# A change to a kernel

A Trainium2 kernel in raw Bass. Each change is traced through the code before it is run; then its result is given, and at the end why.

## The inputs

From the reference program:

~~~python
kernel_name = 'mk_gps_d2_gnn_r16_1d46fa'
~~~

The reference program's inputs, by name, type and shape:

~~~text
x: float32 [3125, 256]
src: int32 [100000]
dst: int32 [100000]
L0_gnn_W_ae: float32 [256, 512]
L0_gnn_b_ae: float32 [512]
L0_gnn_W1: float32 [512, 512]
L0_gnn_b1: float32 [512]
L0_gnn_W2: float32 [512, 256]
L0_gnn_b2: float32 [256]
L0_mix_Wq: float32 [256, 256]
L0_mix_Wkv: float32 [512, 256]
L0_mix_Wproj: float32 [256, 256]
L0_mix_bproj: float32 [256]
L0_ffn_W_gat: float32 [256, 16]
L0_ffn_att_src: float32 [4, 4]
L0_ffn_att_dst: float32 [4, 4]
L0_ffn_b_gat: float32 [16]
L0_ffn_ln_gamma: float32 [16]
L0_ffn_ln_beta: float32 [16]
L0_ffn_W1: float32 [4, 256, 512]
L0_ffn_b1: float32 [4, 512]
L0_ffn_W2: float32 [4, 512, 256]
L0_ffn_b2: float32 [4, 256]
L0_ffn_edge_index: int32 [2, 65536]
L1_gnn_W1: float32 [256, 256]
L1_gnn_W2: float32 [256, 256]
L1_mix_Wqkv: float32 [768, 256]
L1_mix_bqkv: float32 [768]
L1_mix_Wproj: float32 [256, 256]
L1_mix_bproj: float32 [256]
L1_mix_temperature: float32 [1, 8, 1, 1]
L1_ffn_Wr: float32 [256, 8]
L1_ffn_br: float32 [8]
L1_ffn_W1: float32 [8, 256, 256]
L1_ffn_b1: float32 [8, 256]
L1_ffn_g1: float32 [8, 256]
L1_ffn_be1: float32 [8, 256]
L1_ffn_m1: float32 [8, 256]
L1_ffn_v1: float32 [8, 256]
L1_ffn_W2: float32 [8, 256, 256]
L1_ffn_b2: float32 [8, 256]
L1_ffn_g2: float32 [8, 256]
L1_ffn_be2: float32 [8, 256]
L1_ffn_m2: float32 [8, 256]
L1_ffn_v2: float32 [8, 256]
L1_ffn_Wo: float32 [8, 256, 256]
L1_ffn_bo: float32 [8, 256]
~~~

## The kernel

This version passes the check below. Parts that the changes do not touch are left out, as marked.

~~~python
from contextlib import ExitStack, contextmanager
import concourse.bass as bass
from concourse import mybir
ALU = mybir.AluOpType
ACT = mybir.ActivationFunctionType
F32 = mybir.dt.float32
F32R = mybir.dt.float32r
# ... lines 8 to 13 stand in the diff
N = 3125
C = 256
T = 25
P = N // T
G = 5
TG = T // G
NG = TG * P
HALVES = ((0, 313), (313, 312))
HID = 512
E = 100000
CHUNKS = 782
# ... lines 25 to 30 stand in the diff
LN_EPS = 1e-5
ROUND = 12582912.0
WIDE = 128 * T
EXPERTS0 = 4
# ... lines 35 to 37 left out
OWN = N // 125
SLOTS = 128
LISTROWS = ELIST // SLOTS + 125 + 1
LIST2 = LISTROWS * SLOTS
OWNERS = 125
SORT_PER_TILE = 4
SORT_PER_GROUP = 14
KEYS1 = OWN + 1
# ... lines 46 to 48 left out
ACCS = 20
# ... lines 50 to 52 left out
X = DH + 1
def graph_kernel(nc, a, out):
    with ExitStack() as top:
        part_sems = []
        def sem(name):
            part_sems.append(nc.alloc_semaphore(name=name))
            return part_sems[-1]
# ... lines 60 to 67 left out
        ps = top.enter_context(nc.psum_tensor("ps", [128, 8, 512], F32))
        psflat = ps[:].rearrange("p b n -> p (b n)")
        adjacency = dram("adjacency", (T, 128, N))
        ranges_dram = dram("ranges_dram", (OWNERS, 2))
# ... lines 72 to 93 left out
        class Steps:
# ... lines 95 to 110 left out
            def loop(self, count, each):
                before = self.base + self.n
                with self.eng.Fori(0, count) as i:
                    self.base, self.n = i * each + before, 0
                    yield i
                    assert self.n == each, self.n
                self.base, self.n = count * each + before, 0
        def alone(eng, signal, value):
            eng.wait_ge(signal, value)
            eng.sem_inc(waits_met, 1)
# ... lines 121 to 147 left out
        class Places:
            def __init__(self, tag, nkeys, key, scans, places, q):
                self.key, self.scans, self.places = key, scans, places
                self.masks = [q(f"{tag}_mask{i}", [128, EW], I16) for i in range(2)]
# ... lines 152 to 162 left out
            def count(self, step, first, pairs):
                with step.loop(pairs, 2) as pair:
                    for i in range(2):
                        k = ds(pair * 2 + (first + i), 1)
                        step.late(nc.vector.tensor_scalar(self.junk[i][:], self.key[:], iota_k[:, k], None, ALU.is_equal,
# ... lines 168 to 173 left out
            def offsets(self, dve, step, bank, padded=None):
# ... lines 175 to 180 left out
                else:
                    step(nc.vector.tensor_scalar(padded[:], self.cnt[:], SLOTS / 2 - 0.5, 1.0 / SLOTS, ALU.add, ALU.mult))
                    step(nc.vector.tensor_scalar(padded[:], padded[:], ROUND, ROUND, ALU.add, ALU.subtract))
                    step(nc.vector.tensor_scalar(padded[:], padded[:], float(SLOTS), None, ALU.mult))
                step(nc.vector.tensor_tensor_scan(self.first[:], padded[:], padded[:], 0.0, ALU.add, ALU.max))
                step(nc.vector.tensor_tensor(self.first[:], self.first[:], padded[:], ALU.subtract))
                step(nc.vector.tensor_tensor(self.offs[:], ps[:, bank, 0:self.nkeys], self.first[:], ALU.add))
            def place(self, step, k):
                for i in range(2):
                    step.late(nc.vector.tensor_scalar(self.masks[i][:], self.key[:], iota_k[:, ds(k + i, 1)], None,
                                                      ALU.is_equal), 1)
# ... lines 192 to 200 left out
        def scatter_to(pool, start, stop, idx, val, idx_buf, val_buf, dst, limit, staged, scattered):
            def group(g):
# ... lines 203 to 210 left out
            if start == 0:
                group(0)
                start = 1
            with pool.Fori(start, stop) as g:
                alone(pool, scattered, g * 512)
                group(g)
            pool.wait_ge(scattered, stop * 512)
        with ExitStack() as phase:
            def s(name, shape, dt=F32):
# ... lines 220 to 230 stand in the diff
                def q(name, shape, dt=F32):
                    return prep.enter_context(nc.sbuf_tensor(name, shape, dt))
                src_i = q("src_i", [128, CHUNKS_PAD], I32)
                dst_i = q("dst_i", [128, CHUNKS_PAD], I32)
                srcf = q("srcf", [128, CHUNKS_PAD])
                dstf = q("dstf", [128, CHUNKS_PAD])
                src_hi = q("src_hi", [128, CHUNKS_PAD])
                dst_hi = q("dst_hi", [128, CHUNKS_PAD])
                neg_hi = q("neg_hi", [128, CHUNKS_PAD])
                chunk_max = q("chunk_max", [128, CHUNKS_PAD])
                chunk_nmin = q("chunk_nmin", [128, CHUNKS_PAD])
                chunk_iota = q("chunk_iota", [128, CHUNKS_PAD])
                touched = q("touched", [128, CHUNKS_PAD])
                work = q("work", [128, CHUNKS_PAD])
# ... lines 245 to 248 left out
                ranges_f = q("ranges_f", [1, OWNERS, 2])
                runs_sum = q("runs_sum", [1, OWNERS])
                runs_row = q("runs_row", [1, OWNERS])
# ... lines 252 to 273 left out
                def _(sp):
# ... lines 275 to 289 left out
                    sp.dma_start(ranges_dram, rng[0:OWNERS, :]).then_inc(range_out, 16)
# ... lines 291 to 293 left out
                    sp.wait_ge(filled, 48 + 16 * -(-LISTROWS // 128))
                @block.gpsimd
                def _(pool):
                    def iota(out, pattern, base, mult):
# ... lines 298 to 305 stand in the diff
                    nc.gpsimd.memset(tri[:], 1.0).then_inc(made, 1)
                    nc.gpsimd.memset(loop_blocks[:], 0.0).then_inc(made, 1)
                    iota(fill[:], [[0, EW]], DROPPED, 0)
                    iota(fill2[:], [[0, 672]], 31, 0)
                    nc.gpsimd.memset(no_sums[:], 0.0).then_inc(made, 1)
# ... lines 311 to 317 stand in the diff
                    nc.gpsimd.partition_all_reduce(chunk_max[:], dst_hi[:], 128, RMAX).then_inc(reduced, 1)
                    nc.gpsimd.partition_all_reduce(chunk_nmin[:], neg_hi[:], 128, RMAX).then_inc(reduced, 1)
                @block.tensor
                def _(pe):
# ... lines 322 to 324 left out
                def _(dve):
                    step = Steps(dve, dve_step)
                    def quotient(out, in_, d):
                        step(nc.vector.tensor_scalar(out, in_, -(d // 2), 1.0 / d, ALU.add, ALU.mult))
                        step(nc.vector.tensor_scalar(out, out, ROUND, ROUND, ALU.add, ALU.subtract))
                    dve.wait_ge(landed, 64)
                    dve.wait_ge(made, 13)
                    step(nc.vector.memset(own_ident[:], 0.0))
                    for k in range(TG):
                        own_cols = slice(k * OWN, (k + 1) * OWN)
                        step(nc.vector.tensor_copy(own_ident[:, k, own_cols], ident[:, own_cols]))
                    step(nc.vector.tensor_scalar(srcf[:], src_i[:], float(N - 1), None, ALU.min))
                    step(nc.vector.tensor_copy(dstf[:], dst_i[:]))
                    quotient(src_hi[:], srcf[:], P)
                    quotient(dst_hi[:], dstf[:], OWN)
                    step(nc.vector.tensor_scalar(neg_hi[:], dst_hi[:], -1.0, None, ALU.mult))
# ... lines 341 to 348 stand in the diff
                                                        ALU.is_ge, ALU.mult))
                    step(nc.vector.scalar_tensor_tensor(work[:], touched[:], -4096.0, chunk_iota[:],
                                                        ALU.mult, ALU.add))
                    step(nc.vector.tensor_reduce(rng[:, 0:1], work[:], AX.X, ALU.min))
                    step(nc.vector.tensor_scalar(rng[:, 0:1], rng[:, 0:1], 4096.0, float(CHUNKS), ALU.add, ALU.min))
                    step(nc.vector.scalar_tensor_tensor(work[:], chunk_iota[:], 1.0, touched[:], ALU.add, ALU.mult))
                    step(nc.vector.tensor_reduce(last[:], work[:], AX.X, ALU.max))
                    step(nc.vector.tensor_tensor(last[:], last[:], rng[:, 0:1], ALU.subtract))
                    step(nc.vector.tensor_scalar(last[:], last[:], 1.0 / RUN, (RUN - 1) / (2.0 * RUN), ALU.mult, ALU.add))
                    step(nc.vector.tensor_scalar(last[:], last[:], ROUND, ROUND, ALU.add, ALU.subtract))
                    step(nc.vector.tensor_scalar(rng[:, 1:2], last[:], 1.0, None, ALU.max))
                    dve.sem_inc(ranged, 1)
                    step(nc.vector.tensor_scalar(esrc[:], esrc_i[:], float(N - 1), None, ALU.min))
                    step(nc.vector.tensor_scalar(edst[:], edst_i[:], float(DROPPED), None, ALU.min))
                    quotient(emajor[:], edst[:], OWN)
                    step(nc.vector.scalar_tensor_tensor(ekey[:], emajor[:], float(-OWN), edst[:], ALU.mult, ALU.add))
                    step(nc.vector.tensor_scalar(emajor[:], edst[:], float(N), 64.0, ALU.is_ge, ALU.mult))
# ... lines 366 to 368 left out
                    sort1.begin(step, float(ELIST + 1))
# ... lines 370 to 377 left out
                    step(nc.vector.tensor_copy(runs_row[:], ranges_f[:, :, 1]))
                    step(nc.vector.tensor_tensor_scan(runs_sum[:], runs_row[:], runs_row[:], 0.0, ALU.add, ALU.max))
                    step(nc.vector.tensor_tensor(ranges_row[:, :, 2], runs_sum[:], runs_row[:], ALU.subtract))
                    step(nc.vector.tensor_copy(ranges_row[:, :, 3], runs_sum[:]))
# ... lines 382 to 390 stand in the diff
                val_buf = q("val_buf1", [128, 32], I32)
                deg_sqrt = q("deg_sqrt", [P, T])
                deg_most = q("deg_most", [128, 1])
                deg_all = q("deg_all", [128, 1])
# ... lines 395 to 402 stand in the diff
                staged = sem("stage1")
                scattered = sem("scatter1")
                parts_summed = sem("degree_summed")
                deg_ready = sem("deg_ready")
                sqrt_ready = sem("sqrt_ready")
                SUM_BANK = (0, 2, 4, 0, 2)
# ... lines 409 to 414 left out
                def ranges_of(engine, group):
                    why = "the ranges were clamped when they were made"
                    _, values = nc.values_load_multi_w_load_instructions(
                        ranges_row[0:1, ds(group, 1), :].rearrange("a g n -> a (g n)"), engines=[engine], min_val=0,
                        max_val=OWNERS * CHUNKS)
                    return (nc.s_assert_within(values[0], 0, CHUNKS, skip_runtime_bounds_check_because=why),
                            nc.s_assert_within(values[1], 1, CHUNKS // RUN + 1, skip_runtime_bounds_check_because=why),
                            values[2],
                            nc.s_assert_within(values[3], 1, OWNERS * CHUNKS, skip_runtime_bounds_check_because=why))
                @block.vector
                def _(dve):
                    nc.vector.memset(counts[:], 0.0).then_inc(prepared, 1)
                    nc.vector.memset(hot_src[:], 1.0).then_inc(prepared, 1)
                    dve.wait_ge(prepared, 2)
                    with dve.Fori(0, T) as tile:
# ... lines 430 to 447 stand in the diff
                    dve.wait_ge(sqrt_ready, 1)
                    nc.vector.reciprocal(dinv[:], deg_sqrt[:])
                    nc.vector.memset(deg_most[:], 0.0).then_inc(most_ready, 1)
                    dve.wait_ge(most_ready, 1)
                    nc.vector.tensor_reduce(deg_most[0:P, :], deg_sqrt[:], AX.X, ALU.max).then_inc(most_ready, 1)
                    dve.wait_ge(most_reduced, 1)
# ... lines 454 to 477 stand in the diff
                def _(act):
                    act.wait_ge(prepared, 2)
# ... lines 480 to 493 stand in the diff
                @block.sync
                def _(sp):
                    with sp.Fori(0, T) as tile:
# ... lines 497 to 503 stand in the diff
                    sp.wait_ge(parts_in, 16)
        class Parts:
            def __init__(self, tag, stack):
# ... lines 507 to 511 left out
            def write(self, step, j, t, rows):
# ... lines 513 to 515 left out
                nc.vector.tensor_tensor(self.lo[:, ds(t, 1), :].rearrange("p t c -> p (t c)"), whole, lead.bitcast(F32),
                                        ALU.subtract)
                return nc.vector.tensor_copy(self.hi[:, ds(t, 1), :].rearrange("p t c -> p (t c)"), lead.bitcast(F32))
        def layer_norm(tag, xnT, u=None, parts=None, spill=False, pool_program=None):
            with ExitStack() as phase, nc.Block() as block:
                def s(name, shape, dt=F32):
                    return phase.enter_context(nc.sbuf_tensor(f"{tag}_{name}", shape, dt))
# ... lines 523 to 539 left out
                def _(dve):
# ... lines 541 to 545 left out
                    step(nc.vector.tensor_tensor(diff[:], stats[:, :, 1], stats[:, :, 4], ALU.subtract))
# ... lines 547 to 796 left out
        class SecondSort:
            def __init__(self, stack):
                def q(name, shape, dt=F32):
                    return stack.enter_context(nc.sbuf_tensor(name, shape, dt))
# ... lines 801 to 818 left out
            def begin(self, dve):
# ... lines 820 to 824 left out
                step(nc.vector.tensor_scalar(self.owner[:], self.dsts[:], -(OWN // 2), 1.0 / OWN, ALU.add, ALU.mult))
                step(nc.vector.tensor_scalar(self.owner[:], self.owner[:], ROUND, ROUND, ALU.add, ALU.subtract))
                step(nc.vector.scalar_tensor_tensor(self.dsts[:], self.owner[:], float(-OWN), self.dsts[:],
# ... lines 828 to 831 left out
                self.places.begin(step, float(LIST2 + 1))
            def turn_columns(self, pe):
                nc.tensor.matmul(ps[0:OWNERS, 7, 0:1], self.padded[0:1, 0:OWNERS], ones[0:1, 0:1], start=True, stop=True)
                nc.tensor.matmul(ps[0:OWNERS, 7, 2:3], self.places.first[0:1, 0:OWNERS], ones[0:1, 0:1], start=True,
                                 stop=True).then_inc(self.columns, 1)
            def finish(self, dve):
# ... lines 838 to 842 left out
                step(nc.vector.tensor_scalar(blocks2[0:OWNERS, :], ps[0:OWNERS, 7, 0:1], 1.0 / SLOTS, None, ALU.mult))
                step(nc.vector.tensor_scalar(start2[0:OWNERS, :], ps[0:OWNERS, 7, 2:3], 1.0 / SLOTS, None, ALU.mult))
# ... lines 845 to 847 left out
                step(nc.vector.tensor_scalar(self.most[:], self.most[:], ROUND, ROUND, ALU.add, ALU.subtract))
# ... lines 849 to 859 left out
        with ExitStack() as layer:
# ... lines 861 to 863 left out
            with ExitStack() as conv:
# ... lines 865 to 871 left out
                with ExitStack() as phase, nc.Block() as block:
                    def s(name, shape, dt=F32):
                        return phase.enter_context(nc.sbuf_tensor(name, shape, dt))
# ... lines 875 to 894 left out
                    def _(pe):
                        pe.wait_ge(landed, 80)
                        sort.turn_columns(pe)
                        with pe.Fori(0, G) as g:
                            piece = 0
                            for first, n in HALVES:
                                for m in range(4):
                                    pe.wait_ge(piece_out, g * 16 + (piece + 1))
                                    o = ps[:, piece % 2, 0:n]
                                    cols = slice(m * 128, (m + 1) * 128)
                                    for c in range(2):
                                        nc.tensor.matmul(o, w_ae[:, c, cols], aggT[:, c, ds(g * NG + first, n)],
                                                         start=(c == 0), stop=False)
                                    nc.tensor.matmul(o, b_ae[0:1, cols], sT[0:1, ds(g * NG + first, n)],
                                                     start=False, stop=True).then_inc(piece_done, 1)
                                    piece += 1
                            for half, (first, n) in enumerate(HALVES):
                                for m in range(4):
                                    pe.wait_ge(piece_out, g * 16 + max(piece + 1, 4 * half + 6))
# ... lines 914 to 926 left out
                    def _(act):
                        act.wait_ge(landed, 80)
                        act.sem_inc(piece_out, 2)
                        with act.Fori(0, G) as g:
                            piece = 0
                            for stage in range(2):
                                for first, n in HALVES:
                                    for m in range(4):
# ... lines 935 to 938 left out
                                        else:
                                            ins = nc.scalar.activation(h1T[:, m, first:first + n],
                                                                       ps[:, piece % 2, 0:n], ACT.Sigmoid,
                                                                       bias=b1[:, m:m + 1])
# ... lines 943 to 963 left out
                with ExitStack() as phase, nc.Block() as block:
# ... lines 965 to 994 left out
                    def _(act):
# ... lines 996 to 999 left out
                        def group(g, last):
# ... lines 1001 to 1010 left out
                        with act.Fori(0, G - 1) as g:
                            group(g, False)
                        group(G - 1, True)
                        act.wait_ge(xn_landed, 16)
            with ExitStack() as mix:
# ... lines 1016 to 1019 left out
                with ExitStack() as phase, nc.Block() as block:
                    def s(name, shape, dt=F32):
                        return phase.enter_context(nc.sbuf_tensor(name, shape, dt))
# ... lines 1023 to 1050 left out
                    def _(pool):
# ... lines 1052 to 1055 left out
                        for h in range(4):
                            w = slice(h * DH, (h + 1) * DH)
# ... lines 1058 to 1138 left out
                with ExitStack() as phase, nc.Block() as block:
                    def s(name, shape, dt=F32):
                        return phase.enter_context(nc.sbuf_tensor(name, shape, dt))
# ... lines 1142 to 1183 left out
                    def _(dve):
# ... lines 1185 to 1188 left out
                        with step.loop(G, 8) as g:
# ... lines 1190 to 1200 left out
                            nc.vector.tensor_tensor(x_g, x_g, bproj[:].unsqueeze(1).to_broadcast([P, TG, C]),
# ... lines 1202 to 1210 left out
        with ExitStack() as layer:
            xnT = layer.enter_context(nc.sbuf_tensor("xnT1", [128, 2, N], F32))
            layer_norm("ln1", xnT, pool_program=lambda pool: second_scatter(pool, 15, 16))
            with ExitStack() as phase, nc.Block() as block:
                def s(name, shape, dt=F32):
                    return phase.enter_context(nc.sbuf_tensor(name, shape, dt))
# ... lines 1217 to 1242 left out
                def _(pe):
                    pe.wait_ge(landed, 48)
                    with pe.Fori(0, G) as g:
                        for half, (first, n) in enumerate(HALVES):
                            pe.wait_ge(piece_out, g * 2 + (half + 1))
                            for c in range(2):
                                last = nc.tensor.matmul(ps[0:16, half, 0:n], w_gat[:, c, :],
# ... lines 1250 to 1257 left out
                def _(act):
                    act.sem_inc(piece_out, 2)
                    with act.Fori(0, G) as g:
                        for half, (first, n) in enumerate(HALVES):
                            act.wait_ge(piece_done, g * 2 + (half + 1))
                            nc.scalar.activation(hT[:, first:first + n], ps[0:16, half, 0:n],
                                                 ACT.Copy).then_inc(piece_out, 1)
                @block.vector
                def _(dve):
# ... lines 1267 to 1276 left out
                    for side in range(2):
                        step(nc.vector.tensor_tensor(prod[:], table[:, :, 0:16],
                                                     att[:, side:side + 1, :].to_broadcast([P, T, 16]), ALU.mult))
# ... lines 1280 to 1282 left out
            with ExitStack() as routed:
                sums_got = routed.enter_context(nc.sbuf_tensor("sums_got", [128, OWN, ACCS], F32))
                with ExitStack() as phase, nc.Block() as block:
                    def s(name, shape, dt=F32):
                        return phase.enter_context(nc.sbuf_tensor(name, shape, dt))
# ... lines 1288 to 1311 left out
                    sums = s("gsums", [128, ACCS, SLOTS + 1])
                    sums_out = s("sums_out", [128, SLOTS, ACCS])
                    upto = s("upto", [128, OWN, SLOTS])
                    terms = s("terms", [128, 16, SLOTS])
                    ends = s("ends", [128, OWN])
                    ends_part = s("ends_part", [128, OWN])
                    own_iota = s("own_iota", [128, OWN])
                    end_i = s("end_i", [128, OWN], I32)
# ... lines 1320 to 1332 left out
                    def look_up(dve, step, n, q):
                        step(nc.vector.tensor_tensor(over[:], block_f[:], blocks2[:], ALU.is_ge))
                        step(nc.vector.tensor_tensor(row_f[:], start2[:], block_f[:], ALU.add))
                        step(nc.vector.scalar_tensor_tensor(row_f[:], over[:], float(2 * LISTROWS), row_f[:],
                                                            ALU.mult, ALU.add))
                        step(nc.vector.tensor_scalar(row_i[:], row_f[:], float(LISTROWS - 1), None, ALU.min))
# ... lines 1339 to 1344 left out
                    def sum_up(dve, step, b, q):
                        step(nc.vector.tensor_tensor(over[:], block_g[:], blocks2[:], ALU.is_ge))
                        step(nc.vector.tensor_tensor(row_out_f[:], start2[:], block_g[:], ALU.add))
                        step(nc.vector.scalar_tensor_tensor(row_out_f[:], over[:], float(2 * LISTROWS), row_out_f[:],
# ... lines 1349 to 1351 left out
                        step(nc.vector.tensor_tensor(same[:], place[:, 1:SLOTS + 1], place[:, 0:SLOTS], ALU.is_equal))
                        step(nc.vector.tensor_scalar(head_bias[:], same[:], -1.0, BIG, ALU.add, ALU.mult))
                        step(nc.vector.tensor_scalar(first_edge[:], same[:], -1.0, 1.0, ALU.mult, ALU.add))
                        step(nc.vector.tensor_tensor(
                            upto[:], place[:, 1:SLOTS + 1].unsqueeze(1).to_broadcast([128, OWN, SLOTS]),
                            own_iota[:].unsqueeze(2).to_broadcast([128, OWN, SLOTS]), ALU.is_le))
                        step(nc.vector.tensor_reduce(ends_part[:], upto[:], AX.X, ALU.add))
# ... lines 1359 to 1373 left out
                        step(nc.vector.tensor_tensor(gap[:], peak[:, :, 0:SLOTS], peak[:, :, 1:SLOTS + 1], ALU.subtract))
                        step(nc.vector.tensor_scalar(gap[:], gap[:], 0.0, None, ALU.min))
                        step(nc.vector.tensor_tensor(leaky[:], leaky[:], peak[:, :, 1:SLOTS + 1], ALU.subtract))
# ... lines 1377 to 1379 left out
                        step(nc.vector.tensor_tensor(decay[:], decay[:], same[:].unsqueeze(1).to_broadcast([128, 4, SLOTS]),
                                                     ALU.mult))
                        for h in range(4):
                            step(nc.vector.tensor_tensor(
                                terms[:, 4 * h:4 * h + 4, :],
                                fetched[:, q, :, 4 * h:4 * h + 4].rearrange("p n e -> p e n"),
                                weight_in[:, h:h + 1, :].to_broadcast([128, 4, SLOTS]), ALU.mult))
                        for n in range(ACCS):
                            h = n // 4 if n < 16 else n - 16
                            term = terms[:, n, :] if n < 16 else weight_in[:, h, :]
                            step(nc.vector.tensor_tensor_scan(sums[:, n, 1:SLOTS + 1], decay[:, h, :], term,
                                                              sums[:, n, 0:1], ALU.mult, ALU.add))
                        step(nc.vector.tensor_copy(sums[:, :, 0:1], sums[:, :, SLOTS:SLOTS + 1]))
                        dve.wait_ge(out_stored, b * 16 + 16)
                        step(nc.vector.tensor_copy(row_out_i[:], row_out_f[:]))
                        step(nc.vector.tensor_copy(sums_out[:], sums[:, :, 1:SLOTS + 1].rearrange("p n s -> p s n")))
                        dve.sem_inc(out_ready, 1)
                    @block.vector
                    def _(dve):
                        step = Steps(dve, dve_step)
                        for buf, v in ((block_f, 0.0), (block_g, 0.0), (place, -1.0), (dst_score, 0.0), (peak, -BIG),
                                       (sums, 0.0), (ends, 0.0), (sums_out, 0.0), (row_out_f, float(2 * LISTROWS))):
# ... lines 1402 to 1411 left out
                        step(nc.vector.scalar_tensor_tensor(ends[:], start2[:].to_broadcast([128, OWN]), float(SLOTS), ends[:],
# ... lines 1413 to 1416 left out
                    def _(pool):
                        nc.gpsimd.iota(own_iota[:], [[1, OWN]], base=0, channel_multiplier=0,
# ... lines 1419 to 1446 left out
                        for d in range(OWN):
# ... lines 1448 to 1450 left out
                        pool.wait_ge(ends_got, 16 * OWN)
# ... lines 1452 to 1491 left out
                    def _(pe):
                        with pe.Fori(0, EXPERTS0 // 2) as pair:
                            for i in range(2):
                                alone(pe, w_landed[i], pair * 48 + 48)
                                with pe.Fori(0, G) as g:
                                    run = pair * (2 * G) + g + i * G
                                    piece = 0
                                    for first, n in HALVES:
                                        for m in range(4):
                                            pe.wait_ge(piece_out, run * 8 + (piece + 1))
# ... lines 1502 to 1508 left out
                                    pe.wait_ge(piece_out, run * 8 + 10)
                                    for j in range(TG):
                                        alone(pe, rows_out, run * TG + (j + 1))
# ... lines 1512 to 1520 left out
                    def _(act):
# ... lines 1522 to 1530 left out
                        with act.Fori(0, EXPERTS0) as e:
                            with act.Fori(0, G) as g:
                                piece = 0
                                for first, n in HALVES:
                                    for m in range(4):
                                        alone(act, piece_done, e * (8 * G) + g * 8 + (piece + 1))
                                        nc.scalar.activation(hT[:, m, first:first + n], ps[:, piece % 2, 0:n], ACT.Gelu,
                                                             bias=b1[:, ds(e, 1), m]).then_inc(piece_out, 1)
# ... lines 1539 to 1549 left out
                with ExitStack() as own, nc.Block() as gates_block:
                    def q(name, shape, dt=F32):
                        return own.enter_context(nc.sbuf_tensor(name, shape, dt))
                    affine = q("gat_affine", [128, 3, 16])
                    den = q("g_den", [128, OWN, 4])
                    rden = q("g_rden", [128, OWN, 4])
                    feat = q("g_feat", [128, OWN, 16])
# ... lines 1557 to 1576 left out
                    def _(sp):
# ... lines 1578 to 1581 left out
                        sp.dma_start(gates_dram.rearrange("(p d) e -> p (d e)", d=OWN),
                                     own_gates[0:N // OWN, :, :].rearrange("p d e -> p (d e)")).then_inc(gates_out, 16)
# ... lines 1584 to 1670 left out
        with ExitStack() as layer:
# ... lines 1672 to 1679 left out
                    def s(name, shape, dt=F32):
                        return phase.enter_context(nc.sbuf_tensor(name, shape, dt))
# ... lines 1682 to 1761 left out
            with ExitStack() as mix:
# ... lines 1763 to 1779 left out
                with ExitStack() as phase, nc.Block() as block:
                    def s(name, shape, dt=F32):
                        return phase.enter_context(nc.sbuf_tensor(name, shape, dt))
# ... lines 1783 to 1908 left out
                    def _(act):
# ... lines 1910 to 1923 left out
                        for two in range(HEADS // 2):
                            to = scores_kv[:, two, 0:8 * X].rearrange("p (h k e) -> p h k e", h=2, k=4)
                            sums = ps[:, two, 0:8 * X].rearrange("p (h k e) -> p h k e", h=2, k=4)
                            nc.scalar.activation(to[:, :, 0, :], sums[:, :, 0, :], ACT.Copy, scale=factors[:, 0:1])
                            nc.scalar.activation(to[:, :, 1:4, :], sums[:, :, 1:4, :], ACT.Copy, scale=1.0 / N)
                            for h in range(2):
                                cols = slice((8 + h) * X, (9 + h) * X)
# ... lines 1931 to 1981 left out
                with ExitStack() as phase, nc.Block() as block:
                    def s(name, shape, dt=F32):
                        return phase.enter_context(nc.sbuf_tensor(name, shape, dt))
# ... lines 1985 to 2013 left out
                    def _(pe):
                        def turn(g, i):
# ... lines 2016 to 2019 left out
                            for k in range(4):
                                chunk = four * 4 + k
# ... lines 2022 to 2060 left out
                    def _(dve):
# ... lines 2062 to 2083 left out
                        def group(g, last):
# ... lines 2085 to 2095 left out
                    def s(name, shape, dt=F32):
                        return phase.enter_context(nc.sbuf_tensor(name, shape, dt))
# ... lines 2098 to 2161 left out
        with ExitStack() as layer:
# ... lines 2163 to 2165 left out
            norm_shift = layer.enter_context(nc.sbuf_tensor("norm_shift", [128, 2, EXPERTS1, 2], F32))
            layer_norm("ln3", xnT)
            with ExitStack() as phase, nc.Block() as block:
                def s(name, shape, dt=F32):
                    return phase.enter_context(nc.sbuf_tensor(name, shape, dt))
# ... lines 2171 to 2198 left out
                def _(pe):
                    pe.wait_ge(landed, 16 * LOADS)
                    with pe.Fori(0, G) as g:
                        for half, (first, n) in enumerate(HALVES):
                            pe.wait_ge(piece_out, g * 2 + (half + 1))
# ... lines 2204 to 2213 left out
                def _(act):
# ... lines 2215 to 2218 left out
                    with act.Fori(0, G) as g:
                        for half, (first, n) in enumerate(HALVES):
                            act.wait_ge(piece_done, g * 2 + (half + 1))
                            nc.scalar.activation(logitT[:, first:first + n], ps[0:EXPERTS1, half, 0:n], ACT.Identity,
                                                 bias=br[:, 0:1]).then_inc(piece_out, 1)
# ... lines 2224 to 2254 left out
            with ExitStack() as phase, nc.Block() as block:
                def s(name, shape, dt=F32):
                    return phase.enter_context(nc.sbuf_tensor(name, shape, dt))
# ... lines 2258 to 2286 left out
                def _(pe):
                    pe.sem_inc(w_used, 2)
                    with pe.Fori(0, EXPERTS1 // 2) as pair:
                        for i in range(2):
                            alone(pe, w_landed[i], pair * 48 + 48)
                            with pe.Fori(0, G) as g:
                                run = pair * (2 * G) + g + i * G
                                piece = 0
                                for stage in range(2):
                                    for half, (first, n) in enumerate(HALVES):
                                        for m in range(2):
                                            need = piece + 1 if stage == 0 else max(piece + 1, 2 * half + 4)
                                            pe.wait_ge(piece_out, run * 8 + need)
# ... lines 2300 to 2307 left out
                                for j in range(TG):
                                    pe.wait_ge(piece_out, run * 8 + (8 if (j + 1) * P <= HALVES[0][1] else 10))
                                    pe.wait_ge(rows_out, run * TG + (j + 1))
# ... lines 2311 to 2318 left out
                def _(act):
                    act.sem_inc(piece_out, 2)
                    with act.Fori(0, EXPERTS1) as e:
                        with act.Fori(0, G) as g:
                            piece = 0
                            for stage, hT in enumerate((h1T, h2T)):
                                for first, n in HALVES:
                                    for m in range(2):
                                        alone(act, piece_done, e * (8 * G) + g * 8 + (piece + 1))
                                        nc.scalar.activation(hT[:, m, first:first + n], ps[:, piece % 2, 0:n], ACT.Relu,
                                                             scale=norm_scale[:, stage, ds(e, 1), m],
                                                             bias=norm_shift[:, stage, ds(e, 1), m]).then_inc(piece_out, 1)
# ... lines 2331 to 2379 left out
    return run(nc, [feeds], core_ids=[0]).results[0]["out_0"]
~~~

## The check

Each version is built for the chip and then run in the instruction-level simulator with its race detector on. The run must end, and the outputs must be finite and agree with the reference within bounds. A version can fail by a data race, a semaphore race, a deadlock, NaN or inf, wrong values, a read of memory that it has not written, or a refusal by the build. The simulator fills memory that was never written with NaN and refuses most reads of bytes that still belong to an earlier tile. The race detector takes semaphore waits and drains, with what follows from them, as order. Queue order serves between TensorE's matmuls and transposes, except in the row-tile case below; on another engine it does not order a compute instruction's write after an earlier compute instruction's read, whatever the distance. It also counts as data races, when nothing orders them, two engines on one PSUM bank and 32-partition quadrant, reads included; two matmuls from different row tiles of one tiling mode into one bank and quadrant; and two Pool instructions in which different Q7 cores both read or both write the same 16 partitions, the cores being counted from each operand's start partition. A wait on an engine's compute instruction covers its earlier compute instructions. Most reads of SBUF or PSUM bytes last written under another tensor's name are refused, padding included.

## Change 1, to the kernel above

~~~diff
--- before.py
+++ after.py
@@ -8,6 +8,7 @@
 BF16 = mybir.dt.bfloat16
 I32 = mybir.dt.int32
 I16 = mybir.dt.int16
+F16 = mybir.dt.float16
 AX = mybir.AxisListType
 RMAX = bass.bass_isa.ReduceOp.max
 ds = bass.ds
@@ -25,6 +26,8 @@
 RUN = 4
 CHUNKS_PAD = CHUNKS + RUN
 GW = T * 25
+GH = (GW + 1) // 2
+GROUP_STEP = 640
 HEADS = 8
 DH = C // HEADS
 LEAD = -4096
@@ -220,11 +223,12 @@
                 return phase.enter_context(nc.sbuf_tensor(name, shape, dt))
             pos1 = s("pos1", [128, EW], I32)
             val1 = s("val1", [128, EW], I32)
-            neg_group = s("neg_group", [128, OWNERS])
-            col_iota = s("col_iota", [128, GW], I16)
+            neg_group = s("neg_group", [128, OWNERS + 2])
+            col_iota = s("col_iota", [128, 2 * GH, RUN], F16)
+            half_iota = s("half_iota", [128, 2 * GH, RUN], F16)
             own_ident = s("own_ident", [128, TG, P + 1], BF16)
-            loop_blocks = s("loop_blocks", [128, T - 1 + TG * GW], BF16)
-            src_low = s("src_low", [128, CHUNKS_PAD])
+            loop_blocks = s("loop_blocks", [128, T + TG * GW], BF16)
+            src_low = s("src_low", [128, CHUNKS_PAD], F16)
             edge_key = s("edge_key", [128, CHUNKS_PAD])
             ranges_row = s("ranges_row", [1, OWNERS, 4], I32)
             with ExitStack() as prep, nc.Block() as block:
@@ -298,8 +302,8 @@
                         nc.gpsimd.iota(out, pattern, base=base, channel_multiplier=mult,
                                        allow_small_or_imprecise_dtypes=True).then_inc(made, 1)
                     iota(iota_k[:], [[1, KEYS2]], 0, 0)
-                    iota(neg_group[:], [[-4096, OWNERS]], 0, 0)
-                    iota(col_iota[:], [[1, GW]], 0, 0)
+                    iota(neg_group[:], [[-GROUP_STEP // 2, OWNERS + 2]], 0, 0)
+                    iota(col_iota[:], [[1, 2 * GH], [0, RUN]], 0, 0)
                     iota(chunk_iota[:], [[1, CHUNKS_PAD]], 0, 0)
                     iota(tile_col[:], [[0, 1]], 0, 1)
                     iota(neg_col[:], [[0, 1]], 0, -1)
@@ -311,7 +315,7 @@
                     pool.wait_ge(made, 11)
                     nc.gpsimd.affine_select(out=tri[:], in_=tri[:], compare_op=ALU.is_gt, fill=0.0, base=0,
                                             pattern=[[1, 128]], channel_multiplier=-1).then_inc(made, 1)
-                    eye = loop_blocks[:, T - 1:].rearrange("p (d s) -> p d s", s=T)[:, :, 0]
+                    eye = loop_blocks[:, T - 1:T - 1 + TG * GW].rearrange("p (d s) -> p d s", s=T)[:, :, 0]
                     nc.gpsimd.affine_select(out=eye, in_=eye, compare_op=ALU.not_equal, fill=1.0, base=0,
                                             pattern=[[-1, P]], channel_multiplier=1).then_inc(made, 1)
                     pool.wait_ge(keyed, 1)
@@ -341,8 +345,10 @@
                     dve.sem_inc(keyed, 1)
                     step(nc.vector.scalar_tensor_tensor(src_low[:], src_hi[:], float(-P), srcf[:], ALU.mult, ALU.add))
                     step(nc.vector.scalar_tensor_tensor(edge_key[:], dstf[:], float(T), src_hi[:], ALU.mult, ALU.add))
-                    step(nc.vector.scalar_tensor_tensor(edge_key[:], dst_hi[:], float(4096 - OWN * T), edge_key[:],
+                    step(nc.vector.scalar_tensor_tensor(edge_key[:], dst_hi[:], float(GROUP_STEP - OWN * T), edge_key[:],
                                                         ALU.mult, ALU.add))
+                    step(nc.vector.tensor_scalar(edge_key[:], edge_key[:], 0.5, None, ALU.mult))
+                    step(nc.vector.tensor_scalar(half_iota[:], col_iota[:], 0.5, None, ALU.mult))
                     dve.wait_ge(reduced, 2)
                     step(nc.vector.tensor_scalar(touched[:], chunk_nmin[:], neg_col[:], None, ALU.is_ge))
                     step(nc.vector.scalar_tensor_tensor(touched[:], chunk_max[:], tile_col[:], touched[:],
@@ -382,9 +388,10 @@
             with ExitStack() as build, nc.Block() as block:
                 def q(name, shape, dt=F32):
                     return build.enter_context(nc.sbuf_tensor(name, shape, dt))
-                hot_src = q("hot_src", [128, RUN, P + 1], BF16)
-                hot_key = q("hot_key", [128, RUN, GW], BF16)
-                counts = q("counts", [128, TG, GW])
+                hot_src = q("hot_src", [128, P + 1, RUN], BF16)
+                hot_key = [q(f"hot_key{half}", [128, GH, RUN], BF16) for half in range(2)]
+                key_in = q("key_in", [128, TG, CHUNKS_PAD], F16)
+                counts = q("counts", [128, TG, 2, GH])
                 degree_part = q("degree_part", [T, N])
                 degree_row = q("degree_row", [T, P])
                 idx_buf = q("idx_buf1", [128, 32], I32)
@@ -395,8 +402,10 @@
                 most_ready = sem("deg_most_ready")
                 most_reduced = sem("deg_most_reduced")
                 prepared = sem("counts_zeroed")
-                hot_ready = sem("hot_ready")
-                hot_used = sem("hot_used")
+                key_ready = sem("key_ready")
+                src_ready = sem("hot_src_ready")
+                half_ready = [sem(f"hot_key_ready{half}") for half in range(2)]
+                half_used = [sem(f"hot_key_used{half}") for half in range(2)]
                 group_out = sem("group_out")
                 stored = [sem(f"adj_stored{k}") for k in range(TG)]
                 parts_in = sem("degree_parts")
@@ -430,18 +439,22 @@
                         for k in range(TG):
                             group = tile * TG + k
                             first, runs, before, _ = ranges_of(mybir.EngineType.DVE, group)
+                            alone(dve, key_ready, group + 1)
                             with dve.Fori(0, runs) as i:
-                                for j in range(RUN):
-                                    chunk = nc.s_assert_within(
-                                        first + i * RUN + j, 0, CHUNKS_PAD - 1, skip_runtime_bounds_check_because=(
-                                            "a group's runs end with its last chunk, or a run after the first"))
-                                    n = before + i
-                                    dve.wait_ge(hot_used, n * RUN + (j + 1))
-                                    nc.vector.tensor_scalar(hot_src[:, j, 0:P], col_iota[:, 0:P],
-                                                            src_low[:, ds(chunk, 1)], None, ALU.is_equal)
-                                    nc.vector.tensor_scalar(hot_key[:, j, :], col_iota[:], edge_key[:, ds(chunk, 1)],
-                                                            neg_group[:, ds(group, 1)], ALU.subtract,
-                                                            ALU.is_equal).then_inc(hot_ready, 1)
+                                n = before + i
+                                chunk = nc.s_assert_within(
+                                    first + i * RUN, 0, CHUNKS_PAD - RUN, skip_runtime_bounds_check_because=(
+                                        "a group's runs end with its last chunk, or a run after the first"))
+                                def match(out, iota, cols, keys):
+                                    return nc.vector.tensor_tensor(
+                                        out, iota[:, cols, :],
+                                        keys.unsqueeze(1).to_broadcast([128, cols.stop - cols.start, RUN]), ALU.is_equal)
+                                keys = key_in[:, k, ds(chunk, RUN)]
+                                alone(dve, half_used[0], n + 1)
+                                match(hot_key[0][:], half_iota, slice(0, GH), keys).then_inc(half_ready[0], 1)
+                                alone(dve, half_used[1], n + 1)
+                                match(hot_src[:, 0:P, :], col_iota, slice(0, P), src_low[:, ds(chunk, RUN)]).then_inc(src_ready, 1)
+                                match(hot_key[1][:], half_iota, slice(GH, 2 * GH), keys).then_inc(half_ready[1], 1)
                     dve.wait_ge(parts_in, 16)
                     nc.vector.tensor_reduce(degree_row[:], degree_part[:].rearrange("t (d s) -> t d s", s=T), AX.X,
                                             ALU.add).then_inc(parts_summed, 1)
@@ -454,24 +467,27 @@
                     nc.vector.tensor_scalar(many_edges[:], deg_all[0:1, :], 60.0, None, ALU.is_gt)
                 @block.tensor
                 def _(pe):
-                    pe.sem_inc(hot_used, RUN)
+                    for half in range(2):
+                        pe.sem_inc(half_used[half], 1)
                     with pe.Fori(0, T) as tile:
                         for k in range(TG):
                             group = tile * TG + k
                             _, runs, before, _ = ranges_of(mybir.EngineType.PE, group)
-                            sums = psflat[0:P + 1, SUM_BANK[k] * 512:SUM_BANK[k] * 512 + GW]
+                            sums = [ps[0:P + 1, SUM_BANK[k] + half, 0:GH] for half in range(2)]
                             pe.wait_ge(group_out, group + (TG + 1 - SUM_BACK[k]))
-                            for b, e in ((0, 512), (512, GW)):
-                                nc.tensor.matmul(sums[:, b:e], own_ident[0:P, k, :],
-                                                 loop_blocks[0:P, ds(tile * -1 + (T - 1 + k * GW + b), e - b)],
+                            for half in range(2):
+                                nc.tensor.matmul(sums[half], own_ident[0:P, k, :],
+                                                 loop_blocks[0:P, ds(tile * -1 + (T - 1 + k * GW + half * GH), GH)],
                                                  start=True, stop=True, skip_group_check=True)
                             with pe.Fori(0, runs) as i:
-                                for j in range(RUN):
-                                    pe.wait_ge(hot_ready, (before + i) * RUN + (j + 1))
-                                    for b, e in ((0, 512), (512, GW)):
-                                        last = nc.tensor.matmul(sums[:, b:e], hot_src[:, j, :], hot_key[:, j, b:e],
+                                n = before + i
+                                pe.wait_ge(src_ready, n + 1)
+                                for half in range(2):
+                                    pe.wait_ge(half_ready[half], n + 1)
+                                    for j in range(RUN):
+                                        last = nc.tensor.matmul(sums[half], hot_src[:, :, j], hot_key[half][:, :, j],
                                                                 start=False, stop=True, skip_group_check=True)
-                                    last.then_inc(hot_used, 1)
+                                    last.then_inc(half_used[half], 1)
                     pe.wait_ge(parts_summed, 1)
                     nc.tensor.transpose(ps[0:P, 7, 0:T], degree_row[:], ident[0:T, 0:T]).then_inc(deg_ready, 1)
                 @block.scalar
@@ -480,14 +496,20 @@
                     act.sem_inc(group_out, TG)
                     for k in range(TG):
                         act.sem_inc(stored[k], 16)
+                    def key_of(group, k):
+                        nc.scalar.activation(key_in[:, k, :], edge_key[:], ACT.Identity,
+                                             bias=neg_group[:, ds(group, 1)]).then_inc(key_ready, 1)
+                    key_of(0, 0)
+                    key_of(1, 1)
                     with act.Fori(0, T) as tile:
                         for k in range(TG):
                             group = tile * TG + k
+                            key_of(group + 2, (k + 2) % TG)
                             _, _, _, upto = ranges_of(mybir.EngineType.Activation, group)
                             act.wait_ge(stored[k], tile * 16 + 16)
-                            alone(act, hot_used, upto * RUN + RUN)
-                            nc.scalar.activation(counts[0:P + 1, k, :],
-                                                 psflat[0:P + 1, SUM_BANK[k] * 512:SUM_BANK[k] * 512 + GW],
+                            alone(act, half_used[0], upto + 1)
+                            alone(act, half_used[1], upto + 1)
+                            nc.scalar.activation(counts[0:P + 1, k, :, :], ps[0:P + 1, SUM_BANK[k]:SUM_BANK[k] + 2, 0:GH],
                                                  ACT.Copy).then_inc(group_out, 1)
                     act.wait_ge(deg_ready, 1)
                     nc.scalar.activation(deg_sqrt[:], ps[0:P, 7, 0:T], ACT.Sqrt, bias=ones[0:P, 0:1]).then_inc(sqrt_ready, 1)
@@ -497,7 +519,7 @@
                         for k in range(TG):
                             alone(sp, group_out, tile * TG + (k + TG + 1))
                             sp.dma_start(adjacency[ds(tile, 1), :, k * GW:(k + 1) * GW].rearrange("a p n -> (a p) n"),
-                                         counts[:, k, :]).then_inc(stored[k], 16)
+                                         counts[:, k, :, :].rearrange("p h c -> p (h c)")[:, 0:GW]).then_inc(stored[k], 16)
                     for k in range(TG):
                         sp.wait_ge(stored[k], T * 16 + 16)
                     sp.dma_start(degree_part[:], adjacency[:, P, :]).then_inc(parts_in, 16)
~~~

### Trace

1. The hunks, in order.
- `F16`, `GH` = 313, `GROUP_STEP` = 640 are new.
- `neg_group` is [128,127]. `col_iota` and the new `half_iota` are F16 [128,626,4]. `loop_blocks` is one column wider (3150). `src_low` is F16.
- The `neg_group` iota steps by -320; `col_iota` holds each column 4 times.
- `eye` is cut to columns 24:3149.
- The key step is 640; two new DVE steps halve `edge_key` and write `half_iota`.
- `hot_src` is [128,126,4]; two `hot_key` halves [128,313,4]; new `key_in` F16 [128,5,786]; `counts` is [128,5,2,313].
- `hot_ready` and `hot_used` give way to `key_ready`, `src_ready`, `half_ready[0..1]`, `half_used[0..1]`.
- The DVE loop makes three `tensor_tensor` compares a run.
- PE: two banks a group, 313 columns each, one increment a half.
- ACT: `key_of` writes `key_in` two groups ahead; the copy reads two banks.
- SP stores the first 625 of 626 columns.

2. Values of the key. `-GROUP_STEP // 2` is (-640)//2 = -320, so `neg_group[g]` = -320g. With dst = 25h + r, `edge_key` = (25·dst + src_hi + 15h)/2 = 320h + (25r + src_hi)/2. ACT Identity gives key_in = 320(h - g) + local/2, local in 0..624. For h = g the values are halves from 0 to 312, exact in fp16, whose step below 512 is at most 0.25. They match `half_iota` = col/2. For h = g+1 the value is at least 320, above 312.5. For h < g it is at most -8. The largest magnitude for real nodes is 320·126 = 40320, under 65504. For padding entries dst_hi depends on the fill value of `dst_i`, whose lines are left out. With dst = N it is h = 125 and 40000, finite.

3. Column 625. `half_iota` reaches 312.5, a local key of 625, which no edge has. The loop-block matmul for half 1 reads 313 columns from 24 + 625k + 313 - tile. For k = 4, tile 0, that ends at 24 + 2500 + 626 = 3150, the new width, all of it set by `memset(loop_blocks[:], 0.0)`. Column 625 lands in `counts[:, k, 1, 312]`, and `[:, 0:GW]` drops it. The slice that `eye` is taken from still has 3125 columns, 125 × 25.

4. `col_iota` values 0..625 and `src_low` 0..124 are exact in fp16. `half_iota` is written by DVE after `dve.wait_ge(made, 13)`; the number of `made` increments is unchanged. `key_in`, `hot_key` and `hot_src` are written before their first reads: `hot_src` column 125 holds the 1.0 from the memset, covered by `prepared`. All operands are in SBUF from partition 0. A transposed view of the matmul operands steps 4 elements along the partition, inside each row. Added SBUF is about 5 + 4 + 8 KiB a partition; the total cannot be formed from the printed lines.

5. Counts of `half_used`. PE starts each at 1 and adds 1 a run, so after run n each is n + 2. DVE run n waits `half_used[0] >= n + 1`: run 0 passes on the start value, run 7 passes once PE has finished half 0 of run 6. PE waits `src_ready` and `half_ready[half]` at n + 1, each raised once a run by DVE. ACT waits `upto + 1`, where `upto` is the cumulative count of runs, so it is met after run upto - 1, the group's last. Each semaphore has one incrementing engine, and DVE cannot raise `half_ready` for run n+1 before PE releases run n.

6. Is `hot_src` overwritten while PE still reads it? Run n-1 reads it in both halves. DVE writes it after `alone(dve, half_used[1], n + 1)`, which is raised on the last half-1 matmul of run n-1. The Trainium skill, in TensorE: Matmul & The Clock Gate, states that matmuls start and end in program order, so that increment also covers the half-0 reads. `hot_key[0]` is guarded by `half_used[0]`, and `hot_key[1]` by the `half_used[1]` wait that stands before it.

7. Does ACT overwrite a `key_in` slot that DVE still reads? At group g, ACT writes slot (k+2) % 5 with group g+2. The last reader of that slot is DVE at group g-3. At group 3, ACT writes slot 0, read by group 0. Before that, ACT at group 2 waited `half_used[1] >= upto(2) + 1`. That increment follows PE's wait on `half_ready[1]` for the last run of group 2, and a wait on a DVE instruction covers its earlier ones, group 0's compares included. At groups 0, 1, 2 the slots 2, 3, 4 are fresh. At group 124 ACT writes group 126 into slot 1, after waiting on group 123, and group 124 reads slot 4. `neg_group` index 126 is inside 127.

8. Write after write on ACT: slot s is rewritten five groups later. The first write raised `key_ready`, DVE waited on it, and the chain through `half_ready` and `half_used` returns to ACT before the second write. `key_ready`: DVE group g waits g + 1; the increments come in group order, 127 in all, and the two extra are waited by no one.

9. Deadlock? `key_of(0)` and `key_of(1)` wait only on `prepared`. `key_of(g+2)` comes before ACT's waits for group g. DVE at group g needs key g, issued in ACT's trip g-2, which needs only group g-3 done. PE waits on `group_out` as before. No cycle forms.

10. PSUM. Group k used banks `SUM_BANK[k]` and the next one for 625 flat columns; it now uses the same two with 313 each, 1252 bytes a bank. Each bank gets one `start=True` matmul, then accumulating ones onto the same columns. The Trainium skill, in PSUM — Partial Sum Buffer, states that the first matmul clears bits only in its own bank, so the halves do not disturb each other. ACT reads banks b and b+1 only after both `half_used` waits, while PE works on the next group's pair. `SUM_BACK` is left out; the bank pairs and the `group_out` wait are unchanged by the diff.

11. Chunk range. `chunk` = first + 4i reads four columns. The old bound of last index 785 equals the new bound of start 782. An empty group has first = 782 and reads the padding 782..785, which `key_of` writes along with all 786 columns.

12. Weighing. The keys are exact and distinct, the semaphore counts agree, and the banks stay apart. The riskiest new access is ACT's write of `key_in[:, (k+2) % TG, :]`, closed by `alone(act, half_used[1], upto + 1)` of the trip before. The open points are fp16 overflow on padding keys and SBUF space, neither of which the printed lines show to fail. The forecast is a pass.

Verdict before the run: it passes the check (chance of passing: 73 in 100).

### Result

The version passed the check. It also gave the right result on a Trainium2 chip.

## Why change 1 passed

A near version produced NaN or inf:

~~~text
NonfiniteError: key_in has 30048 nonfinite elements, 18.75%
~~~

From that version to this one:

~~~diff
--- before.py
+++ after.py
@@ -28,4 +28,5 @@
 GW = T * 25
 GH = (GW + 1) // 2
+GROUP_STEP = 640
 HEADS = 8
 DH = C // HEADS
@@ -225,4 +226,5 @@
             neg_group = s("neg_group", [128, OWNERS + 2])
             col_iota = s("col_iota", [128, 2 * GH, RUN], F16)
+            half_iota = s("half_iota", [128, 2 * GH, RUN], F16)
             own_ident = s("own_ident", [128, TG, P + 1], BF16)
             loop_blocks = s("loop_blocks", [128, T + TG * GW], BF16)
@@ -301,5 +303,5 @@
                                        allow_small_or_imprecise_dtypes=True).then_inc(made, 1)
                     iota(iota_k[:], [[1, KEYS2]], 0, 0)
-                    iota(neg_group[:], [[-4096, OWNERS + 2]], 0, 0)
+                    iota(neg_group[:], [[-GROUP_STEP // 2, OWNERS + 2]], 0, 0)
                     iota(col_iota[:], [[1, 2 * GH], [0, RUN]], 0, 0)
                     iota(chunk_iota[:], [[1, CHUNKS_PAD]], 0, 0)
@@ -344,6 +346,8 @@
                     step(nc.vector.scalar_tensor_tensor(src_low[:], src_hi[:], float(-P), srcf[:], ALU.mult, ALU.add))
                     step(nc.vector.scalar_tensor_tensor(edge_key[:], dstf[:], float(T), src_hi[:], ALU.mult, ALU.add))
-                    step(nc.vector.scalar_tensor_tensor(edge_key[:], dst_hi[:], float(4096 - OWN * T), edge_key[:],
+                    step(nc.vector.scalar_tensor_tensor(edge_key[:], dst_hi[:], float(GROUP_STEP - OWN * T), edge_key[:],
                                                         ALU.mult, ALU.add))
+                    step(nc.vector.tensor_scalar(edge_key[:], edge_key[:], 0.5, None, ALU.mult))
+                    step(nc.vector.tensor_scalar(half_iota[:], col_iota[:], 0.5, None, ALU.mult))
                     dve.wait_ge(reduced, 2)
                     step(nc.vector.tensor_scalar(touched[:], chunk_nmin[:], neg_col[:], None, ALU.is_ge))
@@ -442,14 +446,14 @@
                                     first + i * RUN, 0, CHUNKS_PAD - RUN, skip_runtime_bounds_check_because=(
                                         "a group's runs end with its last chunk, or a run after the first"))
-                                def match(out, cols, keys):
+                                def match(out, iota, cols, keys):
                                     return nc.vector.tensor_tensor(
-                                        out, col_iota[:, cols, :],
+                                        out, iota[:, cols, :],
                                         keys.unsqueeze(1).to_broadcast([128, cols.stop - cols.start, RUN]), ALU.is_equal)
                                 keys = key_in[:, k, ds(chunk, RUN)]
                                 alone(dve, half_used[0], n + 1)
-                                match(hot_key[0][:], slice(0, GH), keys).then_inc(half_ready[0], 1)
+                                match(hot_key[0][:], half_iota, slice(0, GH), keys).then_inc(half_ready[0], 1)
                                 alone(dve, half_used[1], n + 1)
-                                match(hot_src[:, 0:P, :], slice(0, P), src_low[:, ds(chunk, RUN)]).then_inc(src_ready, 1)
-                                match(hot_key[1][:], slice(GH, 2 * GH), keys).then_inc(half_ready[1], 1)
+                                match(hot_src[:, 0:P, :], col_iota, slice(0, P), src_low[:, ds(chunk, RUN)]).then_inc(src_ready, 1)
+                                match(hot_key[1][:], half_iota, slice(GH, 2 * GH), keys).then_inc(half_ready[1], 1)
                     dve.wait_ge(parts_in, 16)
                     nc.vector.tensor_reduce(degree_row[:], degree_part[:].rearrange("t (d s) -> t d s", s=T), AX.X,
~~~

The weakest place is the F16 `key_in`, which holds `edge_key` plus `neg_group`. The deciding rule is the range of the format: fp16 ends at 65504. The message reports its breach as nonfinite elements.

The near version kept the step 4096. With h the key's `dst_hi` and g the group, its key is 4096(h − g) + local. That reaches 65536 at h − g = 16 and is stored as inf.

The message fits a compare. 30048 is 18.75% of 160256 = 128 × 313 × 4, the broadcast of `keys` in a `hot_key` `match`. So 30048 / 313 = 96 of 512 keys were nonfinite. Also 782 × 128 − 100000 = 96, so these are likely the padding entries, whose fill value is left out.

This version holds through `GROUP_STEP = 640`, the line `tensor_scalar(edge_key[:], edge_key[:], 0.5, None, ALU.mult)` and the iota step `-GROUP_STEP // 2`. For real nodes the magnitude is at most 320 × 126 = 40320. Without the halving it would be 640 × 126 = 80640, still too large (not run). A group's own keys are halves from 0 to 312, exact in fp16 and matched against `half_iota`. Other groups give at least 320 or at most −8, so they match nothing.

The trace in hindsight. Step 2 decided it, with the bound 40320 under 65504 and the gap between groups. Steps 5 to 8 closed the ordering of `key_in`, `hot_src` and `hot_key`.

Step 9 says the key "needs only group g-3 done". ACT's trip g-3 also waits on `stored[k]`, the store of group g-8. That wait closes no cycle.

Step 2 rested on the left-out fill of `dst_i` and tried dst = N as a guess. Step 10 rested on the left-out `SUM_BACK`, and step 4 could not total SBUF. The result settles both doubts of step 12: the build found space, and no compare met a nonfinite key. The padding doubt is likely where the near version failed.

To carry over. When a key computed in fp32 is moved into an F16 buffer, compute its largest magnitude over all groups and padding entries against 65504. Also check that the values meant to match are exact in fp16.
